# A change to a kernel

A Trainium2 kernel in raw Bass. Each change is traced through the code before it is run; then its result is given, and at the end why.

## The inputs

From the reference program:

~~~python
kernel_name = 'mk_conv_seq_d2_conv_nchw128_r2_e094ff'
~~~

The reference program's inputs, by name, type and shape:

~~~text
x: float32 [32, 64, 56, 56]
L0_conv_w1: float32 [64, 64, 3, 3]
L0_conv_gamma1: float32 [64]
L0_conv_beta1: float32 [64]
L0_conv_w2: float32 [64, 64, 3, 3]
L0_conv_gamma2: float32 [64]
L0_conv_beta2: float32 [64]
L1_conv_a: float32 [64]
L1_conv_b: float32 [64]
L1_conv_alpha_table: float32 [32, 8]
L1_conv_mix: float32 [64, 8]
L1_conv_id_gain: float32 [64]
L1_conv_bias: float32 [64]
~~~

## The kernel

This version passes the check below. Parts that the changes do not touch are left out, as marked.

~~~python
from contextlib import ExitStack
import concourse.bass as bass
from concourse import mybir
F32 = mybir.dt.float32
F16 = mybir.dt.float16
BF16 = mybir.dt.bfloat16
I32 = mybir.dt.int32
U16 = mybir.dt.uint16
ALU = mybir.AluOpType
ACT = mybir.ActivationFunctionType
AX = mybir.AxisListType
N, C, H, W = 32, 64, 56, 56
P = 2 * C
PAIRS = N // 2
PX = H * W
HP, WP = H + 2, W + 2
TAPS = 9
ROWS = 7
TILE = ROWS * W
TILES = 4
BANDS = 2
BAND = H // BANDS
EARLY_TILES = 2
EARLY_ROWS = ((0, 15), (27, 43))
LATE_ROWS = ((15, 27), (43, H))
HB = BAND + 2
COUNTS = 2 * TILES
BANK = 512
EPS = 1e-5
SPLIT = 64.0
K = 32
R = 8
CHUNK = PX // 2
CHUNKS = 2 * PAIRS
SUB = CHUNK // 4
QUADS = 4
TABLES = 5
STEPS = 16
CENTRES = STEPS + 1
T_ABS, T_CUBE, T_SQ, T_LIN, T_VAL = range(TABLES)
SIGN_QUADS = (1, 2, 3)
VECTOR_QUADS = (0,)
GROUP = 32
BUFS = 4
COPIES = 256
SHIFT = 192.0
POINT = 2.0 ** 25
TOP = 33 * POINT - 128
WIDEN = 256.0
GAMMA1, BETA1, GAMMA2, BETA2, SP_A, SP_B, ID_GAIN, BIAS, N_PAR = range(9)
(BN1_S, BN1_B, BN2_S, BN2_B, U_S, U_B, U_FLOOR, U_LO, U_HI, NEG_B2, AMP, INV_AMP, CELL_B,
 N_CST) = range(14)
def wait_past(eng, sem, count):
    if not isinstance(count, int) or count > 0:
        eng.wait_ge(sem, count)
# ... lines 56 to 60 left out
def convolutions(nc, sem, keep, wts, par_dram, mix_t, alpha_t, x, y1, y2):
    with ExitStack() as ctx:
        def sb(name, shape, dt=F32):
            return ctx.enter_context(nc.sbuf_tensor(name, shape, dt))
        xin = [sb(f"xin{b}", [P, PX]) for b in range(2)]
        split = [[sb(f"split{b}{part}", [P, HP * WP], F16) for part in range(2)] for b in range(2)]
        band_split = [[sb(f"band_split{b}{part}", [P, 2 * HB * WP], F16) for part in range(2)] for b in range(2)]
        halo = [sb(f"halo{b}", [P, 2 * W]) for b in range(2)]
        yout = [sb(f"yout{b}", [P, PX]) for b in range(2)]
        stats = sb("stats", [P, PAIRS * COUNTS, 6])
        mv = sb("mv", [P, 2])
        mean2 = sb("mean2", [P, 2])
        tmp = sb("tmp", [P, 8])
        raw = [sb(f"w_raw{n}", [P, TAPS * C]) for n in range(2)]
        below = [sb(f"w_below{n}", [P, TAPS * C]) for n in range(2)]
# ... lines 76 to 92 left out
        dhi = sb("dhi", [P, 2, TABLES, QUADS])
        dlo = sb("dlo", [P, 2, TABLES, QUADS])
        acc = ctx.enter_context(nc.psum_tensor("acc", [P, 2 * TILES, BANK], F32))
        ps_small = acc[:, 2 * TILES - 1, TILE:BANK]
        par, cst, avg, thr = keep["par"], keep["cst"], keep["avg"], keep["thr"]
        w_loaded = [sem(f"w_loaded{n}") for n in range(2)]
        small_loaded = sem("small_loaded")
# ... lines 100 to 103 left out
        early_hi = sem("early_hi_done")
        early_lo = sem("early_lo_done")
        halo_hi = sem("halo_hi_done")
        halo_lo = sem("halo_lo_done")
        w_chain = sem("w_chain")
        w_ready = sem("first_weights_ready")
# ... lines 110 to 114 left out
        tile_begun = sem("tile_begun")
        steps_ready = sem("steps_ready")
        chain = sem("table_chain")
        borders_clear = sem("borders_clear")
        band_borders_clear = sem("band_borders_clear")
        normed = sem("normed")
        hi_done = sem("hi_done")
        lo_done = sem("lo_done")
        tile_done = sem("tile_done")
        evacuated = sem("evacuated")
        counted = sem("counted")
        tail = sem("bn_chain")
        stats_ready = sem("stats_ready")
        mean_ready = sem("mean_ready")
        var_ready = sem("var_ready")
        root_ready = sem("root_ready")
        bn_ready = sem("bn_ready")
        spline_ready = sem("spline_constants_ready")
# ... lines 133 to 135 left out
        def inner(t, first, end):
            return t[:, :].rearrange("p (h w) -> p h w", h=HP)[:, 1 + first:1 + end, 1:W + 1]
        def rows(t, first, end):
            return t[:, :].rearrange("p (h w) -> p h w", h=H)[:, first:end, :]
        def pieces(g, conv):
            if isinstance(g, int) and g == 0:
                return [(True, first, end) for first, end in EARLY_ROWS] + [(False, first, end) for first, end in LATE_ROWS]
            return [(False, 0, H)]
        def late(g):
            return g + 2
        def lo_late(g, conv):
            return g + 2 if conv == 0 else PAIRS + 1 + 2 * (g - PAIRS + 1)
        def bands(t):
            return t[:, :].rearrange("p (r h w) -> p r h w", r=2, h=HB)
        def band_inner(t):
            return bands(t)[:, :, 1:1 + BAND, 1:W + 1]
        def halo_row(t, band):
            own = slice(band * C, (band + 1) * C)
            row = HB - 1 if band == 0 else 0
            return bands(t)[own, :, row, 1:W + 1]
        def halo_of(t, band):
            return t[band * C:(band + 1) * C, :].rearrange("p (r w) -> p r w", r=2)
# ... lines 158 to 163 left out
        def is_last(n):
            return n in (half_rounds - 1, 2 * half_rounds - 1)
        @block.sync
        def _(sp):
            for first, end in EARLY_ROWS:
                sp.dma_start(xin[0][:, first * W:end * W], x[0][:, first * W:end * W]).then_inc(early_loaded, 16)
            for half in range(2):
                sp.dma_start(raw[0][half * C:(half + 1) * C, :], wts[0]).then_inc(w_loaded[0], 16)
            for first, end in LATE_ROWS:
                sp.dma_start(xin[0][:, first * W:end * W], x[0][:, first * W:end * W]).then_inc(late_loaded, 16)
            sp.dma_start(xin[1][:, :], x[1]).then_inc(loaded[1], 16)
            for half in range(2):
                sp.dma_start(raw[1][half * C:(half + 1) * C, :], wts[1]).then_inc(w_loaded[1], 16)
                sp.dma_start(par[half * C:(half + 1) * C, :], par_dram).then_inc(small_loaded, 16)
                sp.dma_start(mix_sb[:, half * C:(half + 1) * C], mix_t).then_inc(small_loaded, 16)
# ... lines 179 to 224 left out
        def _(pool):
            done = [0]
            def link(ins):
                done[0] += 1
                ins.then_inc(pool_chain, 1)
                pool.wait_ge(pool_chain, done[0])
            link(pool.memset(avg[:, :], 0.0))
            for base in (0, -C, C):
                link(pool.affine_select(out=avg[:, :], in_=avg[:, :], compare_op=ALU.not_equal, fill=0.5,
                                        base=base, pattern=[[-1, P]], channel_multiplier=1))
            pool.memset(tmp[:, 7:8], 0.0).then_inc(averaging_ready, 1)
            link(pool.memset(ident4[:, :], 0.0))
            for g in range(4):
                link(pool.affine_select(out=ident4[:, :], in_=ident4[:, :], compare_op=ALU.not_equal, fill=1.0,
                                        base=-g * GROUP, pattern=[[-1, GROUP]], channel_multiplier=1))
            link(pool.memset(cst[:, CELL_B:CELL_B + 1], SHIFT - 0.5 + 2.0 ** -10))
            for q in range(QUADS):
                for g in range(4):
                    above = SHIFT + 1 + 2 * (4 * q + g)
                    link(pool.memset(thr[g * GROUP:(g + 1) * GROUP, q:q + 1],
                                     0.5 - above if q in SIGN_QUADS else above))
                    link(pool.memset(keep["above"][g * GROUP:(g + 1) * GROUP, q:q + 1], above))
            pool.wait_ge(w_loaded[1], 32)
            link(pool.tensor_scalar(below[1][:, :], raw[1][:, :], 0.0, None, ALU.is_lt))
            link(pool.tensor_scalar(signs[1][:, :], raw[1][:, :], 0.0, None, ALU.is_gt))
            link(pool.tensor_tensor(signs[1][:, :], signs[1][:, :], below[1][:, :], ALU.subtract))
            pool.wait_ge(w_chain, 2)
            for part in range(2):
                pool.tensor_scalar(keep["w"][1][part][:, :], signs[1][:, :], row_scale[:, part:part + 1],
                                   None, ALU.mult).then_inc(second_weights_ready, 1)
            pool.wait_ge(steps_ready, 1)
            for t in range(TABLES):
                for half in range(2):
                    for q in range(QUADS):
                        for part, d in enumerate((dhi, dlo)):
                            link(pool.tensor_scalar(keep["diag"][part][:, half, t, q, :], ident4[:, :],
                                                    d[:, half, t, q:q + 1], None, ALU.mult))
        @block.scalar
        def _(act):
            def hi_parts(g, b, i, conv):
                if not (isinstance(g, int) and g < 2):
                    act.wait_ge(tile_done, TILES * (g - 1))
                if conv == 1:
                    act.wait_ge(loaded[b], 16 * (half_rounds - 1 + b) + 48 * (i - half_rounds + 1))
                    normed_so_far = 2 * (g - PAIRS)
                    for t in (xin[b], halo[b]):
                        act.activation(t[:, :], t[:, :], ACT.Relu, bias=cst[:, BN1_B:BN1_B + 1],
                                       scale=cst[:, BN1_S:BN1_S + 1]).then_inc(normed, 1)
                    act.wait_ge(normed, normed_so_far + 2)
                    for band in range(BANDS):
                        act.activation(halo_row(band_split[b][0], band), halo_of(halo[b], band),
                                       ACT.Identity, scale=1.0 / SPLIT).then_inc(halo_hi, 1)
                    act.activation(band_inner(band_split[b][0]),
                                   xin[b][:, :].rearrange("p (r h w) -> p r h w", r=2, h=BAND),
                                   ACT.Identity, scale=1.0 / SPLIT).then_inc(hi_done, 1)
                    return
                for early, first, end in pieces(g, conv):
                    if early:
                        act.wait_ge(early_loaded, 32)
                    elif isinstance(g, int) and g == 0:
                        act.wait_ge(late_loaded, 32)
                    else:
                        act.wait_ge(loaded[b], 16 * i + 16 * b)
                    act.activation(inner(split[b][0], first, end), rows(xin[b], first, end),
                                   ACT.Identity, scale=1.0 / SPLIT).then_inc(early_hi if early else hi_done, 1)
            def evacuate(g, b, i, conv):
                wait_past(act, stored[b], 16 * i)
                wait_past(act, counted, COUNTS * (g - 1))
                for part in range(2):
                    act.wait_ge(tile_done, TILES * g + 2 * part + 2)
                    act.activation(yout[b][:, :].rearrange("p (r k x) -> p k r x", r=2, k=TILES)[:, 2 * part:2 * part + 2],
                                   acc[:, 4 * part:4 * part + 4, 0:TILE].rearrange("p (k r) x -> p k r x", r=2),
                                   ACT.Copy).then_inc(evacuated, 1)
            def convolve(conv):
                start = conv * half_rounds
                hi_parts(2 * start, 0, start, conv)
                def body(i, n):
                    hi_parts(2 * i + 1, 1, i, conv)
                    evacuate(2 * i, 0, i, conv)
                    if not is_last(n):
                        hi_parts(2 * i + 2, 0, i + 1, conv)
                    evacuate(2 * i + 1, 1, i, conv)
                rounds(act, conv, body)
                act.wait_ge(var_ready, conv + 1)
                act.activation(tmp[:, 2:3], tmp[:, 1:2], ACT.Sqrt).then_inc(root_ready, 1)
                act.wait_ge(bn_ready, conv + 1)
                if conv == 1:
                    act.wait_ge(spline_ready, 2)
            act.wait_ge(w_chain, 1)
            act.activation(tmp[:, 5:6], row_scale[:, 0:1], ACT.Identity)
            convolve(0)
            convolve(1)
        @block.vector
        def _(dve):
            count = {w_chain: 0, chain: 0, tail: 0}
            def link(ins, of):
                count[of] += 1
                ins.then_inc(of, 1)
                dve.wait_ge(of, count[of])
            for part, scale in enumerate((SPLIT, 1.0)):
                link(dve.memset(row_scale[:, part:part + 1], scale), w_chain)
            for t in (*split[0], *split[1]):
                image = t[:, :].rearrange("p (h w) -> p h w", h=HP)
                dve.memset(image[:, 0:HP:HP - 1, :], 0.0).then_inc(borders_clear, 1)
                dve.memset(image[:, 1:H + 1, 0:WP:WP - 1], 0.0).then_inc(borders_clear, 1)
            def clear_bands():
                for t in (*band_split[0], *band_split[1]):
                    for r in range(2):
                        image = bands(t)[:, r]
                        dve.memset(image[0:C, 0:1, 1:W + 1], 0.0).then_inc(band_borders_clear, 1)
                        dve.memset(image[C:P, HB - 1:HB, 1:W + 1], 0.0).then_inc(band_borders_clear, 1)
                        dve.memset(image[:, :, 0:WP:WP - 1], 0.0).then_inc(band_borders_clear, 1)
            dve.wait_ge(w_loaded[0], 32)
            link(dve.tensor_scalar(below[0][:, :], raw[0][:, :], 0.0, None, ALU.is_lt), w_chain)
            link(dve.scalar_tensor_tensor(out=signs[0][:, :], in0=raw[0][:, :], scalar=0.0, in1=below[0][:, :],
# ... lines 340 to 343 left out
            def lo_parts(g, b, conv):
                if conv == 1:
                    for band in range(BANDS):
                        dve.wait_ge(halo_hi, 2 * (g - PAIRS) + band + 1)
                        dve.scalar_tensor_tensor(out=halo_row(band_split[b][1], band),
                                                 in0=halo_row(band_split[b][0], band), scalar=-SPLIT,
                                                 in1=halo_of(halo[b], band), op0=ALU.mult,
                                                 op1=ALU.add).then_inc(halo_lo, 1)
                    dve.wait_ge(hi_done, late(g))
                    for r in range(2):
                        image = xin[b][:, r * CHUNK:(r + 1) * CHUNK].rearrange("p (h w) -> p h w", h=BAND)
                        dve.scalar_tensor_tensor(out=band_inner(band_split[b][1])[:, r],
                                                 in0=band_inner(band_split[b][0])[:, r], scalar=-SPLIT, in1=image,
                                                 op0=ALU.mult, op1=ALU.add).then_inc(lo_done, 1)
                    return
                for early, first, end in pieces(g, conv):
                    if early:
                        dve.wait_ge(early_hi, 1 + EARLY_ROWS.index((first, end)))
                    elif (first, end) in LATE_ROWS:
                        dve.wait_ge(hi_done, late(g) - 1 + LATE_ROWS.index((first, end)))
                    else:
                        dve.wait_ge(hi_done, late(g))
                    dve.scalar_tensor_tensor(out=inner(split[b][1], first, end), in0=inner(split[b][0], first, end),
                                             scalar=-SPLIT, in1=rows(xin[b], first, end), op0=ALU.mult,
                                             op1=ALU.add).then_inc(early_lo if early else lo_done, 1)
            def take_stats(g, b, base):
                for t in range(COUNTS):
                    part, r, k = t // 4, t // 2 % 2, t // 4 * 2 + t % 2
                    dve.wait_ge(evacuated, 2 * g + 1 + part)
                    own = slice((r * TILES + k) * TILE, (r * TILES + k + 1) * TILE)
                    dve.bn_stats(stats[:, bass.ds(COUNTS * (g - base) + t, 1), :], yout[b][:, own]).then_inc(counted, 1)
            def copy_table():
                dve.wait_ge(table_ready, 1)
                dve.tensor_copy(ctl[:, :, 2:K + 2],
                                ps_small[:, 0:3 * K].rearrange("p (l k) -> p l k", l=3)).then_inc(table_copied, 1)
            def normalised_tables():
                def col(c):
                    return cst[:, c:c + 1]
# ... lines 382 to 421 left out
                link(dve.tensor_tensor(keep["first"][:, :], keep["plain"][:, :], halves[:, :], ALU.add), chain)
# ... lines 423 to 431 left out
                def col(c):
                    return cst[:, c:c + 1]
# ... lines 434 to 444 left out
            def spline_constants():
                def col(c):
                    return cst[:, c:c + 1]
                t = tmp[:, 6:7]
                dve.wait_ge(bn_ready, 2)
                link(dve.tensor_scalar(col(NEG_B2), col(BN2_B), -1.0, None, ALU.mult), tail)
                link(dve.tensor_tensor(t, col(U_S), col(BN2_B), ALU.mult), tail)
                link(dve.tensor_tensor(col(U_B), t, col(U_FLOOR), ALU.add), tail)
                link(dve.tensor_tensor(t, par[:, ID_GAIN:ID_GAIN + 1], col(BN2_B), ALU.mult), tail)
                link(dve.tensor_tensor(t, t, par[:, BIAS:BIAS + 1], ALU.add), tail)
                link(dve.tensor_tensor(t, t, col(INV_AMP), ALU.mult), tail)
                for name in ("first", "plain"):
                    first = keep[name][:, T_VAL:T_VAL + 1]
                    dve.tensor_tensor(first, first, t, ALU.add).then_inc(spline_ready, 1)
                dve.wait_ge(spline_ready, 2)
            def norm(conv, s, gamma):
                dve.wait_ge(counted, (conv + 1) * PAIRS * COUNTS)
                dve.bn_aggr(mv[:, :], stats[:, :, :]).then_inc(stats_ready, 1)
                dve.wait_ge(mean_ready, conv + 1)
                link(dve.tensor_copy(mean2[:, :], ps_small[:, 96:98]), tail)
                link(dve.tensor_tensor(tmp[:, 0:1], mv[:, 0:1], mean2[:, 0:1], ALU.subtract), tail)
                link(dve.tensor_tensor(tmp[:, 0:1], tmp[:, 0:1], tmp[:, 0:1], ALU.mult), tail)
                link(dve.tensor_scalar(tmp[:, 0:1], tmp[:, 0:1], EPS, None, ALU.add), tail)
                dve.tensor_tensor(tmp[:, 1:2], tmp[:, 0:1], mean2[:, 1:2], ALU.add).then_inc(var_ready, 1)
                dve.wait_ge(root_ready, conv + 1)
                root, r, t = tmp[:, 2:3], tmp[:, 3:4], tmp[:, 4:5]
                link(dve.reciprocal(r, root), tail)
                link(dve.tensor_tensor(t, r, r, ALU.mult), tail)
                link(dve.tensor_tensor(t, t, tmp[:, 1:2], ALU.mult), tail)
                link(dve.tensor_scalar(t, t, -0.5, 1.5, ALU.mult, ALU.add), tail)
                link(dve.tensor_tensor(r, r, t, ALU.mult), tail)
                scale, bias = cst[:, s:s + 1], cst[:, s + 1:s + 2]
                link(dve.tensor_tensor(scale, r, par[:, gamma:gamma + 1], ALU.mult), tail)
                link(dve.tensor_tensor(t, mean2[:, 0:1], scale, ALU.mult), tail)
                dve.tensor_tensor(bias, par[:, gamma + 1:gamma + 2], t, ALU.subtract).then_inc(bn_ready, 1)
            for conv, (s, gamma) in enumerate(((BN1_S, GAMMA1), (BN2_S, GAMMA2))):
                base = conv * PAIRS
                lo_parts(base, 0, conv)
                def body(i, n):
                    lo_parts(2 * i + 1, 1, conv)
                    take_stats(2 * i, 0, base)
                    if n == half_rounds:
                        steps()
                    if n == 0:
                        copy_table()
                        normalised_tables()
                        clear_bands()
                    if not is_last(n):
                        lo_parts(2 * i + 2, 0, conv)
                    take_stats(2 * i + 1, 1, base)
                    if n == 0:
                        coefficients()
                    if n == half_rounds:
                        position_constants()
# ... lines 499 to 502 left out
        def _(pe):
            def spline_tables():
                pe.wait_ge(small_loaded, 13 * 16)
                pe.wait_ge(evacuated, 2)
                for l, mix in enumerate((mix_sb[:, :], mix_by_group[:, 0, :], mix_by_group[:, 1, :])):
                    mm = pe.matmul(ps_small[:, l * K:(l + 1) * K], mix, alpha_sb[:, :], start=True, stop=True)
                mm.then_inc(table_ready, 1)
            def conv_pair(g, b, weights, conv):
                apart = len(pieces(g, conv)) > 1
                if apart:
                    pe.wait_ge(early_lo, 2)
                else:
                    if conv == 1:
                        pe.wait_ge(halo_lo, 2 * (g - PAIRS) + 2)
                    pe.wait_ge(lo_done, lo_late(g, conv))
                with_tables = isinstance(g, int) and g == 1
                for k in range(TILES):
                    if apart and k == EARLY_TILES:
                        pe.wait_ge(lo_done, lo_late(g, conv))
                    if with_tables and k == 1:
                        spline_tables()
                    if with_tables and k == TILES - 1:
                        pe.wait_ge(table_copied, 1)
                    wait_past(pe, evacuated, 2 * (g - 1) + 1 + (k >= 2))
                    pe.sem_inc(tile_begun, 1)
                    for tap in range(TAPS):
                        dy, dx = divmod(tap, 3)
                        for part in range(2):
                            for r in range(2):
                                own = slice(r * C, (r + 1) * C)
                                for h in range(2):
                                    if conv == 0:
                                        first = h * BAND + k * ROWS + dy
                                        image = split[b][part][:, :].rearrange("p (h w) -> p h w", h=HP)
                                    else:
                                        first = k * ROWS + dy
                                        image = bands(band_split[b][part])[:, h]
                                    mm = pe.matmul(acc[h * C:(h + 1) * C, 2 * k + r, 0:TILE],
                                                   weights[part][own, tap * C:(tap + 1) * C],
                                                   image[own, first:first + ROWS, dx:dx + W],
                                                   start=(tap == 0 and part == 0),
                                                   stop=(tap == TAPS - 1 and part == 1))
                    mm.then_inc(tile_done, 1)
            pe.wait_ge(w_ready, 2)
            pe.wait_ge(borders_clear, 8)
            for conv in range(2):
                def body(i, n):
                    for b in range(2):
                        conv_pair(2 * i + b, b, keep["w"][conv], conv)
                rounds(pe, conv, body)
                pe.wait_ge(stats_ready, conv + 1)
                if conv == 0:
                    pe.wait_ge(band_borders_clear, 24)
                    pe.wait_ge(averaging_ready, 1)
                    pe.wait_ge(second_weights_ready, 2)
                pe.matmul(ps_small[:, 96:98], avg[:, :], mv[:, :], start=True, stop=True).then_inc(mean_ready, 1)
def spline(nc, sem, keep, y2, x, out):
    with ExitStack() as ctx:
        def sb(name, shape, dt=F32):
            return ctx.enter_context(nc.sbuf_tensor(name, shape, dt))
# ... lines 563 to 569 left out
        tab = [ctx.enter_context(nc.psum_tensor(f"tab{s}", [P, 4, BANK], F32)) for s in range(2)]
        cst, par, thr, first = keep["cst"], keep["par"], keep["thr"], keep["first"]
# ... lines 572 to 590 left out
        def cc(c):
            return cst[:, c:c + 1]
# ... lines 593 to 612 left out
        def _(sp):
            def part(t, i, b):
                return in_front(sp, t[2 * i + b // 2][:, (b % 2) * CHUNK:(b % 2 + 1) * CHUNK])
            def load(i, b):
                c = BUFS * i + b
                ysrc = part(y2, i, b)
                xsrc = part(x, i, b)
                before, free = in_front(sp, c - 1), in_front(sp, 16 * (i + b // BUFS))
                wait_past(sp, offset_ready, before)
                wait_past(sp, cell_ready, before)
                sp.dma_start(place[b % 2][:, :], ysrc).then_inc(y_loaded[b % 2], 16)
                wait_past(sp, stored[b % BUFS], free)
                sp.dma_start(lin[b % BUFS][:, :], xsrc).then_inc(x_loaded[b % BUFS], 16)
            def spread(i, b):
                c = BUFS * i + b
                made, used = in_front(sp, c + 1), in_front(sp, vector_masks(c - 2))
                used_signs = in_front(sp, sign_masks(c - 2))
                sp.wait_ge(cell_ready, made)
                wait_past(sp, mask_ready, used)
                wait_past(sp, sign_mask_ready, used_signs)
                first_two = isinstance(c, int) and c < 2
                for g in range(2 if first_two else 4):
                    for j in range(4):
                        sp.dma_start(cell4[b % 2][g * GROUP:(g + 1) * GROUP, j, :],
                                     cell[b % 2][j * GROUP:(j + 1) * GROUP, :]).then_inc(copied[b % 2], 16)
            def store(i, b):
                dst = part(out, i, b)
                made = in_front(sp, BUFS * i + b + 1)
                sp.wait_ge(whole, made)
                sp.dma_start(dst, lin[b % BUFS][:, :]).then_inc(stored[b % BUFS], 16)
            spread(0, 0)
            load(0, 2)
            spread(0, 1)
            def body(i, b, n):
                if exists(n, b - 1):
                    store(i, b - 1)
                if exists(n, b + 3):
                    load(i, b + 3)
                if exists(n, b + 2):
                    spread(i, b + 2)
            rounds(sp, body)
            store(CHUNKS // BUFS - 1, BUFS - 1)
            for b in range(BUFS):
                sp.wait_ge(stored[b], 16 * (CHUNKS // BUFS))
        @block.scalar
        def _(act):
            def position(i, b):
                act.wait_ge(sum_ready, BUFS * i + b + 1)
                act.activation(place[b % 2][:, :], lin[b % BUFS][:, :], ACT.Identity, bias=cc(U_B),
                               scale=cc(U_S)).then_inc(place_ready, 1)
            def cells(i, b):
                act.wait_ge(fixed_ready, BUFS * i + b + 1)
                wait_past(act, copied[b % 2], 256 * (2 * i + b // 2))
                upper = place[b % 2][:, :].bitcast(U16)[:, 1:2 * CHUNK:2]
                act.activation(cell[b % 2][:, :], upper, ACT.Identity, bias=cc(CELL_B),
                               scale=2.0 ** -9).then_inc(cell_ready, 1)
            def spread(i, b):
                act.wait_ge(cell_ready, BUFS * i + b + 1)
                for g in range(2, 4):
                    for j in range(4):
                        act.dma_start(cell4[b % 2][g * GROUP:(g + 1) * GROUP, j, :],
                                      cell[b % 2][j * GROUP:(j + 1) * GROUP, :]).then_inc(copied[b % 2], 16)
            def sides(i, b):
                c = BUFS * i + b
                act.wait_ge(offset_ready, c + 1)
                wait_past(act, cubes_ready, c)
                act.activation(side[:, :], offset[b % 2][:, :], ACT.Abs, scale=1 / POINT).then_inc(side_ready, 1)
            def sign_mask(i, b, q):
                act.wait_ge(copied[b % 2], 256 * (2 * i + b // 2 + 1))
                wait_past(act, table_ready, TABLES * (BUFS * i + b - 1))
                act.activation(mask[b % 2][q][:, :, :], cell4[b % 2][:, :, :], ACT.Sign,
                               bias=thr[:, q:q + 1]).then_inc(sign_mask_ready, 1)
            position(0, 0)
            cells(0, 0)
            spread(0, 0)
            position(0, 1)
            cells(0, 1)
            spread(0, 1)
            sides(0, 0)
            def body(i, b, n):
                following, after = exists(n, b + 1), exists(n, b + 2)
                if after:
                    position(i, b + 2)
                if following:
                    sign_mask(i, b + 1, SIGN_QUADS[0])
                if after:
                    cells(i, b + 2)
                if following:
                    sign_mask(i, b + 1, SIGN_QUADS[1])
                    sign_mask(i, b + 1, SIGN_QUADS[2])
                    sides(i, b + 1)
            rounds(act, body)
# ... lines 705 to 806 left out
        def _(pe):
            def table(i, b, t):
                c = BUFS * i + b
                wait_past(pe, table_used, TABLES * c + t - 1)
                for q in range(QUADS):
                    if t == 0 and isinstance(c, int) and c == 0:
                        pe.wait_ge(mask_ready, q + 1)
                    elif t == 0 and q in SIGN_QUADS:
                        pe.wait_ge(sign_mask_ready, sign_masks(c - 1) + SIGN_QUADS.index(q) + 1)
                    elif t == 0:
                        pe.wait_ge(mask_ready, vector_masks(c - 1) + VECTOR_QUADS.index(q) + 1)
                    for sub in range(4):
                        for part in range(2):
                            for j in range(4):
                                mm = pe.matmul(tab[(b + t) % 2][j * GROUP:(j + 1) * GROUP, sub, 0:SUB],
                                               keep["diag"][part][:, j % 2, t, q, :],
                                               mask[b % 2][q][:, j, sub * SUB:(sub + 1) * SUB],
                                               start=(q == 0 and part == 0),
                                               stop=(q == QUADS - 1 and part == 1))
                mm.then_inc(table_ready, 1)
            def body(i, b, n):
                for t in range(TABLES):
                    table(i, b, t)
            for i in range(CHUNKS // BUFS):
                for b in range(BUFS):
                    body(i, b, i)
def build(nc, x, w1, w2, par_dram, mix_t, alpha_t, out):
    y1 = nc.dram_tensor("y1_scratch", (PAIRS, P, PX), F32).ap()
    y2 = nc.dram_tensor("y2_scratch", (PAIRS, P, PX), F32).ap()
    x_pairs = x.rearrange("(j a) c h w -> j (a c) (h w)", a=2)
    out_pairs = out.rearrange("(j a) c h w -> j (a c) (h w)", a=2)
    with ExitStack() as ctx:
        def sb(name, shape, dt=F32):
            return ctx.enter_context(nc.sbuf_tensor(name, shape, dt))
        def sem(name):
            return ctx.enter_context(nc.semaphore(name))
        keep = {
            "par": sb("par_sb", [P, N_PAR]),
            "cst": sb("cst", [P, N_CST]),
            "avg": sb("avg", [P, P]),
            "thr": sb("thr", [P, QUADS]),
            "first": sb("first", [P, TABLES]),
# ... lines 849 to 859 left out
def kernel(x, L0_conv_w1, L0_conv_gamma1, L0_conv_beta1, L0_conv_w2, L0_conv_gamma2, L0_conv_beta2,
# ... lines 861 to 874 left out
    args = [nc.dram_tensor("in_" + name, a.shape, F32, kind="ExternalInput").ap() for name, a in arrays.items()]
    out = nc.dram_tensor("out", (N, C, H, W), F32, kind="ExternalOutput").ap()
# ... lines 877 to 880 left out
~~~

## The check

Each version is built for the chip and then run in the instruction-level simulator with its race detector on. The run must end, and the outputs must be finite and agree with the reference within bounds. A version can fail by a data race, a semaphore race, a deadlock, NaN or inf, wrong values, a read of memory that it has not written, or a refusal by the build. The simulator fills memory that was never written with NaN and refuses most reads of bytes that still belong to an earlier tile. The race detector takes semaphore waits and drains, with what follows from them, as order. Queue order serves between TensorE's matmuls and transposes, except in the row-tile case below; on another engine it does not order a compute instruction's write after an earlier compute instruction's read, whatever the distance. It also counts as data races, when nothing orders them, two engines on one PSUM bank and 32-partition quadrant, reads included; two matmuls from different row tiles of one tiling mode into one bank and quadrant; and two Pool instructions in which different Q7 cores both read or both write the same 16 partitions, the cores being counted from each operand's start partition. A wait on an engine's compute instruction covers its earlier compute instructions. Most reads of SBUF or PSUM bytes last written under another tensor's name are refused, padding included.

## Change 1, to the kernel above

~~~diff
--- before.py
+++ after.py
@@ -23,6 +23,7 @@
 EARLY_TILES = 2
 EARLY_ROWS = ((0, 15), (27, 43))
 LATE_ROWS = ((15, 27), (43, H))
+BAND_PIECES = ((0, 15), (15, BAND))
 HB = BAND + 2
 COUNTS = 2 * TILES
 BANK = 512
@@ -69,6 +70,10 @@
         yout = [sb(f"yout{b}", [P, PX]) for b in range(2)]
         stats = sb("stats", [P, PAIRS * COUNTS, 6])
         mv = sb("mv", [P, 2])
+        most = sb("mean_var_of_most", [P, 2])
+        most_scaled = sb("scaled_mean_var_of_most", [P, 2])
+        rest = sb("mean_var_of_rest", [P, 2])
+        apart2 = sb("between", [P, 2])
         mean2 = sb("mean2", [P, 2])
         tmp = sb("tmp", [P, 8])
         raw = [sb(f"w_raw{n}", [P, TAPS * C]) for n in range(2)]
@@ -118,6 +123,8 @@
         borders_clear = sem("borders_clear")
         band_borders_clear = sem("band_borders_clear")
         normed = sem("normed")
+        band_early_hi = sem("early_band_hi_done")
+        band_early_lo = sem("early_band_lo_done")
         hi_done = sem("hi_done")
         lo_done = sem("lo_done")
         tile_done = sem("tile_done")
@@ -141,6 +148,8 @@
             if isinstance(g, int) and g == 0:
                 return [(True, first, end) for first, end in EARLY_ROWS] + [(False, first, end) for first, end in LATE_ROWS]
             return [(False, 0, H)]
+        def split_up(g, conv):
+            return isinstance(g, int) and g == conv * PAIRS
         def late(g):
             return g + 2
         def lo_late(g, conv):
@@ -167,8 +176,6 @@
         def _(sp):
             for first, end in EARLY_ROWS:
                 sp.dma_start(xin[0][:, first * W:end * W], x[0][:, first * W:end * W]).then_inc(early_loaded, 16)
-            for half in range(2):
-                sp.dma_start(raw[0][half * C:(half + 1) * C, :], wts[0]).then_inc(w_loaded[0], 16)
             for first, end in LATE_ROWS:
                 sp.dma_start(xin[0][:, first * W:end * W], x[0][:, first * W:end * W]).then_inc(late_loaded, 16)
             sp.dma_start(xin[1][:, :], x[1]).then_inc(loaded[1], 16)
@@ -244,6 +251,17 @@
                     link(pool.memset(thr[g * GROUP:(g + 1) * GROUP, q:q + 1],
                                      0.5 - above if q in SIGN_QUADS else above))
                     link(pool.memset(keep["above"][g * GROUP:(g + 1) * GROUP, q:q + 1], above))
+            cleared = [0]
+            def clear(region):
+                cleared[0] += 1
+                pool.memset(region, 0.0).then_inc(band_borders_clear, 1)
+                pool.wait_ge(band_borders_clear, cleared[0])
+            for t in (*band_split[0], *band_split[1]):
+                for r in range(2):
+                    image = bands(t)[:, r]
+                    clear(image[0:C, 0:1, 1:W + 1])
+                    clear(image[C:P, HB - 1:HB, 1:W + 1])
+                    clear(image[:, :, 0:WP:WP - 1])
             pool.wait_ge(w_loaded[1], 32)
             link(pool.tensor_scalar(below[1][:, :], raw[1][:, :], 0.0, None, ALU.is_lt))
             link(pool.tensor_scalar(signs[1][:, :], raw[1][:, :], 0.0, None, ALU.is_gt))
@@ -259,14 +277,33 @@
                         for part, d in enumerate((dhi, dlo)):
                             link(pool.tensor_scalar(keep["diag"][part][:, half, t, q, :], ident4[:, :],
                                                     d[:, half, t, q:q + 1], None, ALU.mult))
+        def x_bands(b, first, end):
+            return xin[b][:, :].rearrange("p (r h w) -> p r h w", r=2, h=BAND)[:, :, first:end]
+        def split_bands(b, part, first, end):
+            return band_inner(band_split[b][part])[:, :, first:end]
         @block.scalar
         def _(act):
+            def first_bands(b):
+                for early, (first, end) in zip((True, False), BAND_PIECES):
+                    for t in (x_bands(b, first, end), halo[b][:, :]) if early else (x_bands(b, first, end),):
+                        act.activation(t, t, ACT.Relu, bias=cst[:, BN1_B:BN1_B + 1],
+                                       scale=cst[:, BN1_S:BN1_S + 1]).then_inc(normed, 1)
+                    act.wait_ge(normed, 2 if early else 3)
+                    if early:
+                        for band in range(BANDS):
+                            act.activation(halo_row(band_split[b][0], band), halo_of(halo[b], band),
+                                           ACT.Identity, scale=1.0 / SPLIT).then_inc(halo_hi, 1)
+                    act.activation(split_bands(b, 0, first, end), x_bands(b, first, end), ACT.Identity,
+                                   scale=1.0 / SPLIT).then_inc(band_early_hi if early else hi_done, 1)
             def hi_parts(g, b, i, conv):
                 if not (isinstance(g, int) and g < 2):
                     act.wait_ge(tile_done, TILES * (g - 1))
                 if conv == 1:
                     act.wait_ge(loaded[b], 16 * (half_rounds - 1 + b) + 48 * (i - half_rounds + 1))
-                    normed_so_far = 2 * (g - PAIRS)
+                    if split_up(g, conv):
+                        first_bands(b)
+                        return
+                    normed_so_far = 2 * (g - PAIRS) + 1
                     for t in (xin[b], halo[b]):
                         act.activation(t[:, :], t[:, :], ACT.Relu, bias=cst[:, BN1_B:BN1_B + 1],
                                        scale=cst[:, BN1_S:BN1_S + 1]).then_inc(normed, 1)
@@ -310,6 +347,8 @@
                 act.wait_ge(bn_ready, conv + 1)
                 if conv == 1:
                     act.wait_ge(spline_ready, 2)
+            for half in range(2):
+                act.dma_start(raw[0][half * C:(half + 1) * C, :], wts[0]).then_inc(w_loaded[0], 16)
             act.wait_ge(w_chain, 1)
             act.activation(tmp[:, 5:6], row_scale[:, 0:1], ACT.Identity)
             convolve(0)
@@ -327,13 +366,6 @@
                 image = t[:, :].rearrange("p (h w) -> p h w", h=HP)
                 dve.memset(image[:, 0:HP:HP - 1, :], 0.0).then_inc(borders_clear, 1)
                 dve.memset(image[:, 1:H + 1, 0:WP:WP - 1], 0.0).then_inc(borders_clear, 1)
-            def clear_bands():
-                for t in (*band_split[0], *band_split[1]):
-                    for r in range(2):
-                        image = bands(t)[:, r]
-                        dve.memset(image[0:C, 0:1, 1:W + 1], 0.0).then_inc(band_borders_clear, 1)
-                        dve.memset(image[C:P, HB - 1:HB, 1:W + 1], 0.0).then_inc(band_borders_clear, 1)
-                        dve.memset(image[:, :, 0:WP:WP - 1], 0.0).then_inc(band_borders_clear, 1)
             dve.wait_ge(w_loaded[0], 32)
             link(dve.tensor_scalar(below[0][:, :], raw[0][:, :], 0.0, None, ALU.is_lt), w_chain)
             link(dve.scalar_tensor_tensor(out=signs[0][:, :], in0=raw[0][:, :], scalar=0.0, in1=below[0][:, :],
@@ -349,6 +381,15 @@
                                                  in0=halo_row(band_split[b][0], band), scalar=-SPLIT,
                                                  in1=halo_of(halo[b], band), op0=ALU.mult,
                                                  op1=ALU.add).then_inc(halo_lo, 1)
+                    if split_up(g, conv):
+                        for early, (first, end) in zip((True, False), BAND_PIECES):
+                            dve.wait_ge(band_early_hi if early else hi_done, 1 if early else late(g))
+                            for r in range(2):
+                                dve.scalar_tensor_tensor(out=split_bands(b, 1, first, end)[:, r],
+                                                         in0=split_bands(b, 0, first, end)[:, r], scalar=-SPLIT,
+                                                         in1=x_bands(b, first, end)[:, r], op0=ALU.mult,
+                                                         op1=ALU.add).then_inc(band_early_lo if early else lo_done, 1)
+                        return
                     dve.wait_ge(hi_done, late(g))
                     for r in range(2):
                         image = xin[b][:, r * CHUNK:(r + 1) * CHUNK].rearrange("p (h w) -> p h w", h=BAND)
@@ -366,6 +407,16 @@
                     dve.scalar_tensor_tensor(out=inner(split[b][1], first, end), in0=inner(split[b][0], first, end),
                                              scalar=-SPLIT, in1=rows(xin[b], first, end), op0=ALU.mult,
                                              op1=ALU.add).then_inc(early_lo if early else lo_done, 1)
+            def take_last_stats(g, base):
+                for t in range(COUNTS):
+                    k, r = divmod(t, 2)
+                    dve.wait_ge(tile_done, TILES * g + k + 1)
+                    dve.bn_stats(stats[:, COUNTS * (g - base) + t, :], acc[:, 2 * k + r, 0:TILE]).then_inc(counted, 1)
+            def most_of_stats(conv):
+                dve.wait_ge(counted, (conv * PAIRS + PAIRS - 1) * COUNTS)
+                link(dve.bn_aggr(most[:, :], stats[:, 0:(PAIRS - 1) * COUNTS, :]), tail)
+                link(dve.tensor_scalar(most_scaled[:, :], most[:, :], 1 - 1 / PAIRS, None, ALU.mult), tail)
+                link(dve.tensor_scalar(most_scaled[:, 1:2], most_scaled[:, 1:2], EPS, None, ALU.add), tail)
             def take_stats(g, b, base):
                 for t in range(COUNTS):
                     part, r, k = t // 4, t // 2 % 2, t // 4 * 2 + t % 2
@@ -447,36 +498,44 @@
                     return cst[:, c:c + 1]
                 t = tmp[:, 6:7]
                 dve.wait_ge(bn_ready, 2)
+                link(dve.scalar_tensor_tensor(out=col(U_B), in0=col(U_S), scalar=col(BN2_B), in1=col(U_FLOOR),
+                                              op0=ALU.mult, op1=ALU.add), tail)
                 link(dve.tensor_scalar(col(NEG_B2), col(BN2_B), -1.0, None, ALU.mult), tail)
-                link(dve.tensor_tensor(t, col(U_S), col(BN2_B), ALU.mult), tail)
-                link(dve.tensor_tensor(col(U_B), t, col(U_FLOOR), ALU.add), tail)
-                link(dve.tensor_tensor(t, par[:, ID_GAIN:ID_GAIN + 1], col(BN2_B), ALU.mult), tail)
-                link(dve.tensor_tensor(t, t, par[:, BIAS:BIAS + 1], ALU.add), tail)
-                link(dve.tensor_tensor(t, t, col(INV_AMP), ALU.mult), tail)
+                link(dve.scalar_tensor_tensor(out=t, in0=par[:, ID_GAIN:ID_GAIN + 1], scalar=col(BN2_B),
+                                              in1=par[:, BIAS:BIAS + 1], op0=ALU.mult, op1=ALU.add), tail)
                 for name in ("first", "plain"):
                     first = keep[name][:, T_VAL:T_VAL + 1]
-                    dve.tensor_tensor(first, first, t, ALU.add).then_inc(spline_ready, 1)
+                    dve.scalar_tensor_tensor(out=first, in0=t, scalar=col(INV_AMP), in1=first, op0=ALU.mult,
+                                             op1=ALU.add).then_inc(spline_ready, 1)
                 dve.wait_ge(spline_ready, 2)
             def norm(conv, s, gamma):
                 dve.wait_ge(counted, (conv + 1) * PAIRS * COUNTS)
-                dve.bn_aggr(mv[:, :], stats[:, :, :]).then_inc(stats_ready, 1)
+                link(dve.bn_aggr(rest[:, :], stats[:, (PAIRS - 1) * COUNTS:PAIRS * COUNTS, :]), tail)
+                gap, square = apart2[:, 0:1], apart2[:, 1:2]
+                link(dve.tensor_tensor(gap, rest[:, 0:1], most[:, 0:1], ALU.subtract), tail)
+                link(dve.scalar_tensor_tensor(out=mv[:, :], in0=rest[:, :], scalar=1 / PAIRS, in1=most_scaled[:, :],
+                                              op0=ALU.mult, op1=ALU.add), tail)
+                link(dve.scalar_tensor_tensor(out=square, in0=gap, scalar=(PAIRS - 1) / PAIRS ** 2, in1=gap,
+                                              op0=ALU.mult, op1=ALU.mult), tail)
+                dve.tensor_tensor(mv[:, 1:2], mv[:, 1:2], square, ALU.add).then_inc(stats_ready, 1)
                 dve.wait_ge(mean_ready, conv + 1)
-                link(dve.tensor_copy(mean2[:, :], ps_small[:, 96:98]), tail)
-                link(dve.tensor_tensor(tmp[:, 0:1], mv[:, 0:1], mean2[:, 0:1], ALU.subtract), tail)
-                link(dve.tensor_tensor(tmp[:, 0:1], tmp[:, 0:1], tmp[:, 0:1], ALU.mult), tail)
-                link(dve.tensor_scalar(tmp[:, 0:1], tmp[:, 0:1], EPS, None, ALU.add), tail)
-                dve.tensor_tensor(tmp[:, 1:2], tmp[:, 0:1], mean2[:, 1:2], ALU.add).then_inc(var_ready, 1)
+                dve.wait_ge(stats_ready, conv + 1)
+                var, minus_mean = tmp[:, 1:2], mean2[:, 0:1]
+                link(dve.tensor_tensor(tmp[:, 0:1], mv[:, 0:1], ps_small[:, 96:97], ALU.subtract), tail)
+                dve.scalar_tensor_tensor(out=var, in0=tmp[:, 0:1], scalar=tmp[:, 0:1], in1=ps_small[:, 97:98],
+                                         op0=ALU.mult, op1=ALU.add).then_inc(var_ready, 1)
+                link(dve.tensor_scalar(minus_mean, ps_small[:, 96:97], -1.0, None, ALU.mult), tail)
                 dve.wait_ge(root_ready, conv + 1)
+                dve.wait_ge(var_ready, conv + 1)
                 root, r, t = tmp[:, 2:3], tmp[:, 3:4], tmp[:, 4:5]
                 link(dve.reciprocal(r, root), tail)
-                link(dve.tensor_tensor(t, r, r, ALU.mult), tail)
-                link(dve.tensor_tensor(t, t, tmp[:, 1:2], ALU.mult), tail)
+                link(dve.scalar_tensor_tensor(out=t, in0=r, scalar=var, in1=r, op0=ALU.mult, op1=ALU.mult), tail)
                 link(dve.tensor_scalar(t, t, -0.5, 1.5, ALU.mult, ALU.add), tail)
-                link(dve.tensor_tensor(r, r, t, ALU.mult), tail)
                 scale, bias = cst[:, s:s + 1], cst[:, s + 1:s + 2]
-                link(dve.tensor_tensor(scale, r, par[:, gamma:gamma + 1], ALU.mult), tail)
-                link(dve.tensor_tensor(t, mean2[:, 0:1], scale, ALU.mult), tail)
-                dve.tensor_tensor(bias, par[:, gamma + 1:gamma + 2], t, ALU.subtract).then_inc(bn_ready, 1)
+                link(dve.scalar_tensor_tensor(out=scale, in0=r, scalar=t, in1=par[:, gamma:gamma + 1],
+                                              op0=ALU.mult, op1=ALU.mult), tail)
+                dve.scalar_tensor_tensor(out=bias, in0=minus_mean, scalar=scale, in1=par[:, gamma + 1:gamma + 2],
+                                         op0=ALU.mult, op1=ALU.add).then_inc(bn_ready, 1)
             for conv, (s, gamma) in enumerate(((BN1_S, GAMMA1), (BN2_S, GAMMA2))):
                 base = conv * PAIRS
                 lo_parts(base, 0, conv)
@@ -488,10 +547,13 @@
                     if n == 0:
                         copy_table()
                         normalised_tables()
-                        clear_bands()
                     if not is_last(n):
                         lo_parts(2 * i + 2, 0, conv)
-                    take_stats(2 * i + 1, 1, base)
+                    if is_last(n):
+                        most_of_stats(conv)
+                        take_last_stats(2 * i + 1, base)
+                    else:
+                        take_stats(2 * i + 1, 1, base)
                     if n == 0:
                         coefficients()
                     if n == half_rounds:
@@ -507,43 +569,65 @@
                 for l, mix in enumerate((mix_sb[:, :], mix_by_group[:, 0, :], mix_by_group[:, 1, :])):
                     mm = pe.matmul(ps_small[:, l * K:(l + 1) * K], mix, alpha_sb[:, :], start=True, stop=True)
                 mm.then_inc(table_ready, 1)
-            def conv_pair(g, b, weights, conv):
-                apart = len(pieces(g, conv)) > 1
-                if apart:
+            def taps(b, weights, conv, k, parts):
+                for tap in range(TAPS):
+                    dy, dx = divmod(tap, 3)
+                    for part in parts:
+                        for r in range(2):
+                            own = slice(r * C, (r + 1) * C)
+                            for h in range(2):
+                                if conv == 0:
+                                    first = h * BAND + k * ROWS + dy
+                                    image = split[b][part][:, :].rearrange("p (h w) -> p h w", h=HP)
+                                else:
+                                    first = k * ROWS + dy
+                                    image = bands(band_split[b][part])[:, h]
+                                mm = pe.matmul(acc[h * C:(h + 1) * C, 2 * k + r, 0:TILE],
+                                               weights[part][own, tap * C:(tap + 1) * C],
+                                               image[own, first:first + ROWS, dx:dx + W],
+                                               start=(tap == 0 and part == 0),
+                                               stop=(tap == TAPS - 1 and part == 1))
+                return mm
+            def opening_pair(g, b, weights, conv):
+                if conv == 0:
+                    pe.wait_ge(w_ready, 1)
+                    pe.wait_ge(early_hi, 2)
+                else:
+                    pe.wait_ge(halo_hi, 2)
+                    pe.wait_ge(band_early_hi, 1)
+                for k in range(EARLY_TILES):
+                    wait_past(pe, evacuated, 2 * (g - 1) + 1)
+                    pe.sem_inc(tile_begun, 1)
+                    taps(b, weights, conv, k, (0,))
+                if conv == 0:
+                    pe.wait_ge(w_ready, 2)
                     pe.wait_ge(early_lo, 2)
                 else:
-                    if conv == 1:
-                        pe.wait_ge(halo_lo, 2 * (g - PAIRS) + 2)
-                    pe.wait_ge(lo_done, lo_late(g, conv))
+                    pe.wait_ge(halo_lo, 2)
+                    pe.wait_ge(band_early_lo, 2)
+                for k in range(EARLY_TILES):
+                    taps(b, weights, conv, k, (1,)).then_inc(tile_done, 1)
+                pe.wait_ge(lo_done, lo_late(g, conv))
+                for k in range(EARLY_TILES, TILES):
+                    wait_past(pe, evacuated, 2 * (g - 1) + 2)
+                    pe.sem_inc(tile_begun, 1)
+                    taps(b, weights, conv, k, range(2)).then_inc(tile_done, 1)
+            def conv_pair(g, b, weights, conv):
+                if split_up(g, conv):
+                    opening_pair(g, b, weights, conv)
+                    return
+                if conv == 1:
+                    pe.wait_ge(halo_lo, 2 * (g - PAIRS) + 2)
+                pe.wait_ge(lo_done, lo_late(g, conv))
                 with_tables = isinstance(g, int) and g == 1
                 for k in range(TILES):
-                    if apart and k == EARLY_TILES:
-                        pe.wait_ge(lo_done, lo_late(g, conv))
                     if with_tables and k == 1:
                         spline_tables()
                     if with_tables and k == TILES - 1:
                         pe.wait_ge(table_copied, 1)
                     wait_past(pe, evacuated, 2 * (g - 1) + 1 + (k >= 2))
                     pe.sem_inc(tile_begun, 1)
-                    for tap in range(TAPS):
-                        dy, dx = divmod(tap, 3)
-                        for part in range(2):
-                            for r in range(2):
-                                own = slice(r * C, (r + 1) * C)
-                                for h in range(2):
-                                    if conv == 0:
-                                        first = h * BAND + k * ROWS + dy
-                                        image = split[b][part][:, :].rearrange("p (h w) -> p h w", h=HP)
-                                    else:
-                                        first = k * ROWS + dy
-                                        image = bands(band_split[b][part])[:, h]
-                                    mm = pe.matmul(acc[h * C:(h + 1) * C, 2 * k + r, 0:TILE],
-                                                   weights[part][own, tap * C:(tap + 1) * C],
-                                                   image[own, first:first + ROWS, dx:dx + W],
-                                                   start=(tap == 0 and part == 0),
-                                                   stop=(tap == TAPS - 1 and part == 1))
-                    mm.then_inc(tile_done, 1)
-            pe.wait_ge(w_ready, 2)
+                    taps(b, weights, conv, k, range(2)).then_inc(tile_done, 1)
             pe.wait_ge(borders_clear, 8)
             for conv in range(2):
                 def body(i, n):
~~~

### Trace

1. The hunks, in order.
- `BAND_PIECES`: rows (0,15) and (15,28).
- New SBUF tensors `most`, `most_scaled`, `rest`, `apart2`, each [128,2] fp32.
- New semaphores `band_early_hi`, `band_early_lo`.
- `split_up` is true for g=0 (conv 0) and g=16 (conv 1).
- The two `raw[0]` loads leave SP (`w_loaded[0]`).
- Pool clears the `band_split` borders, chained on `band_borders_clear`.
- `first_bands` on ScalarE: `xin`, `halo`, `band_split[b][0]`, `normed`, `halo_hi`, `band_early_hi`, `hi_done`; `normed_so_far` gains 1.
- The `raw[0]` loads are issued from ScalarE.
- `clear_bands` leaves VectorE.
- `lo_parts` gets a split path: `band_early_lo`, `lo_done`.
- `take_last_stats` reads `acc` banks 0-7; `most_of_stats` aggregates `stats[0:120]`.
- `spline_constants` and `norm` are rewritten: `mv`, `tmp`, `mean2`, `ps_small` (bank 7).
- The VectorE loop uses the new functions when `is_last(n)`.
- TensorE: `taps`, `opening_pair`, `w_ready` waits moved.

2. `rounds` and `half_rounds` are left out. The printed `conv * half_rounds` with pairs `2 * i + b` and `base = conv * PAIRS` gives half_rounds = 8, so the last pairs are g=15 and g=31.

3. Weight loads: two DMAs add 16 each to `w_loaded[0]`, and VectorE still has `dve.wait_ge(w_loaded[0], 32)`, the full total. ScalarE issues them before `act.wait_ge(w_chain, 1)`, so no cycle forms.

4. Pool clears: 4 tensors × 2 images × 3 regions = 24, matching `pe.wait_ge(band_borders_clear, 24)`. Do two Pool writes from different cores overlap unordered? `pool.wait_ge(band_borders_clear, cleared[0])` follows every memset, which orders them. The operands are SBUF. ScalarE's first `band_split` write follows `bn_ready`, hence `mean_ready`, hence TensorE's wait for 24.

5. Opening pair, g=0. Tiles k=0,1 read padded rows 0..15 (h=0) and 28..43 (h=1), which are image rows up to 14 and 27..42, inside `EARLY_ROWS`. Part 0 waits on `early_hi` 2, part 1 on `early_lo` 2, tiles 2 and 3 on `lo_done` 2. `pe.wait_ge(borders_clear, 8)` stays. The increments of `w_ready` are left out. `start` is set at tap 0, part 0 in banks 0-3; each group owns bank 2k+r on partitions h·64..h·64+63, so no later `start` clears an open group's bits. Row tiles r=0 and r=1 write different banks. `tile_done` and `tile_begun` still gain 4.

6. Opening pair, g=16, counts. `normed`: 2 after the early piece, 3 after the late one; g=17 waits for 2·1+1+2 = 5, g=31 for 33, both reached by two increments per pair. `hi_done`: 17 after g=15, 18 after the late piece, and `late(16)` = 18. `lo_done`: 17 after g=15, plus 2 late increments = 19, and `lo_late(16,1)` = 16+1+2 = 19. `band_early_lo` reaches 2, `halo_hi` and `halo_lo` reach 2. Tiles 0,1 read band rows 0..15: border or halo row 0 plus inner rows 0..14, the early piece. The late in-place Relu touches rows 15..27, disjoint from what VectorE reads after `band_early_hi` 1. All counts agree.

7. `take_last_stats`, g=15. VectorE runs `dve.wait_ge(tile_done, TILES * g + k + 1)` and then reads `acc[:, 2 * k + r, 0:TILE]`: 61 for banks 0,1; 62 for banks 2,3; 63 for banks 4,5; 64 for banks 6,7. Against TensorE this is sound: the tile in progress writes other banks, and pair 16 comes after `pe.wait_ge(stats_ready, 1)`.

8. Does ScalarE still read those banks? `evacuate(2 * i + 1, 1, i, conv)` is unchanged and reads `acc[:, 4 * part:4 * part + 4, 0:TILE]` on all 128 partitions: banks 0-3 after `tile_done` 62, banks 4-7 after 64. Is there an order either way?
- ScalarE after VectorE: `wait_past(act, counted, COUNTS * (g - 1))` is 112, the stats through pair 13. The new reads give increments 121..128. `wait_past(act, stored[b], 16 * i)` is 112, an earlier store of `yout[1]`. In the passing code increments 121..128 followed `evacuated` 31, so no unchanged wait ahead of this evacuation can depend on them.
- VectorE after ScalarE: the replaced `take_stats(15)` carried `dve.wait_ge(evacuated, 2 * g + 1 + part)`, values 31 and 32. Both waits are gone. The last one left is 30, in `take_stats(14)`. `most_of_stats` waits on `counted` 120 and `tail` only.

The Trainium skill, PSUM — Partial Sum Buffer, states that two engines on one bank and quadrant collide even when both only read, and that a ScalarE read with a VectorE read was measured to do so. The check counts this pair as a data race. Bank 0 is the first such pair; all eight banks are affected, and g=31 repeats it.

9. What else hung on the removed waits? `pe.matmul(ps_small[:, 96:98], ...)` writes bank 7 after `stats_ready`. That used to follow `counted` 128 and thereby `evacuated` 32. Now the newest `evacuated` value TensorE has seen is 2·14+1+1 = 30, and `stats_ready` carries only 30 as well. The bank 7 write, and VectorE's reads of `ps_small[:, 96:97]` and `[:, 97:98]`, are therefore unordered with ScalarE's read of banks 4-7. This is a second conflict of the same kind, later than step 8. The tap matmuls of pair 16 are covered by `wait_past(pe, evacuated, ...)` at 31 and 32.

10. Values in `norm`. Every count covers 392 elements, so the weights 15/16 and 1/16 and the between-term 15/256·gap² give the pooled mean and variance. EPS is added once in `most_scaled[:, 1:2]` and survives `avg`, whose two entries of 0.5 sum to 1. `t` = r·var·r, `scale` = r·t·gamma, `bias` = −mean·scale + beta match the old lines. `most`, `most_scaled`, `rest` and `apart2` are each written under their own name through `link` before being read. Bank 2k+r holds what `yout` block r·4+k would hold, so the statistics cover the same data.

11. Orders and operands in `norm`. The unlinked write of `var` is followed by `dve.wait_ge(var_ready, conv + 1)` ahead of its VectorE reader, and that of `mv[:, 1:2]` by `dve.wait_ge(stats_ready, conv + 1)`. Each new instruction has at most one PSUM tensor input, and all operands start at partition 0. `spline_constants` computes the same three expressions in fused form, the first two linked on `tail`. SBUF growth is four tiny tensors.

12. Weighing. The printed lines show no refusal, no count mismatch and no cycle before pair 15. The fault of step 8 is a missing order, present on every schedule, and is met at the end of the first convolution, ahead of the bank 7 conflict of step 9. The run is expected to stop there with a data race between VectorE's `bn_stats` and ScalarE's Copy on the banks of `acc`.

Verdict before the run: it fails with a data race (chance of passing: 4 in 100).

### Result

The version failed with a data race.

~~~text
PsumBankConflict: PSUM bank conflict (core 0): Activation READ(acc) and the earlier DVE READ(acc) both use PSUM bank 0, partitions 0-31, and nothing orders them: the earlier instruction is DVE instruction #186 and engine Activation is only synchronized with DVE instructions through #174.
Prior Instruction I-1152 : DVE BNStats wait:S[tile_done]>=61 out=[dt.float32@stats_set+720:[[768, 128], [1, 6]]] in=[dt.float32@acc_set:[[4096, 128], [1, 392]]]  update:S[counted]++1
Current Instruction I-659 : ACT Activation wait:S[tile_done]>=62 out=[dt.float32@yout1_set:[[3136, 128], [392, 2], [1568, 2], [1, 392]]] in=[dt.float32@acc_set:[[4096, 128], [512, 4], [1, 392]], 0, 1, 0] func=ActivationFunctionType.Copy  update:S[evacuated]++1
~~~

## Trying a fix

Steps 8 and 9 found it: DVE #186 is `bn_stats` on bank 0 at `tile_done` 61, and Activation, at 62, knows DVE only through #174. The Copy must wait for `counted` 124 and 128, which keeps the early statistics; the bank 7 matmul must wait for `evacuated` 32.

~~~diff
--- before.py
+++ after.py
@@ -325,9 +325,11 @@
                     act.activation(inner(split[b][0], first, end), rows(xin[b], first, end),
                                    ACT.Identity, scale=1.0 / SPLIT).then_inc(early_hi if early else hi_done, 1)
-            def evacuate(g, b, i, conv):
+            def evacuate(g, b, i, conv, last=False):
                 wait_past(act, stored[b], 16 * i)
                 wait_past(act, counted, COUNTS * (g - 1))
                 for part in range(2):
                     act.wait_ge(tile_done, TILES * g + 2 * part + 2)
+                    if last:
+                        act.wait_ge(counted, COUNTS * g + 4 * part + 4)
                     act.activation(yout[b][:, :].rearrange("p (r k x) -> p k r x", r=2, k=TILES)[:, 2 * part:2 * part + 2],
                                    acc[:, 4 * part:4 * part + 4, 0:TILE].rearrange("p (k r) x -> p k r x", r=2),
@@ -341,5 +343,5 @@
                     if not is_last(n):
                         hi_parts(2 * i + 2, 0, i + 1, conv)
-                    evacuate(2 * i + 1, 1, i, conv)
+                    evacuate(2 * i + 1, 1, i, conv, is_last(n))
                 rounds(act, conv, body)
                 act.wait_ge(var_ready, conv + 1)
@@ -640,4 +642,5 @@
                     pe.wait_ge(averaging_ready, 1)
                     pe.wait_ge(second_weights_ready, 2)
+                pe.wait_ge(evacuated, 2 * PAIRS * (conv + 1))
                 pe.matmul(ps_small[:, 96:98], avg[:, :], mv[:, :], start=True, stop=True).then_inc(mean_ready, 1)
 def spline(nc, sem, keep, y2, x, out):
~~~

Each half of the last Copy now follows the four `bn_stats` on its banks: 124 and 128 for g=15, 252 and 256 for g=31. TensorE writes bank 7 after `evacuated` 32 or 64, and VectorE reads it after `mean_ready`. No cycle appears, since `take_last_stats` waits only on `tile_done` and pair 15 needs only `evacuated` 30. The remaining risk is a fault hidden later, in the split opening of g=16 or the rewritten constants, or in left-out lines. Chance of passing: 87 in 100.

The patched version passed the check.

The check reports no fault in the patched version, which was not run on a chip. The two `counted` waits cure the race and keep statistics taken from `acc`. Given up are the overlap of each last Copy with the `bn_stats` of its own banks, and a mean matmul free of the evacuation: it now waits for both halves. That added wait rests on step 9, since no run tested it alone.

## Why change 1 failed

The Trainium skill, PSUM — Partial Sum Buffer, gives the rule: two engines on one bank and quadrant collide even when both only read, raising `PSUM_COLLISION` and mostly returning wrong data. A chip would be harmed whenever the reads overlap in time (not run). Before the change, `take_stats` read `yout` in SBUF after `evacuated`, which left the tile columns of `acc` ScalarE as their only reader.

The trace in hindsight. Steps 8 and 9 decided it and hold: step 8 compared ScalarE's wait on `counted` with the new increments and named bank 0, and step 9 followed what else had hung on the removed waits. Step 2 inferred half_rounds = 8 with `rounds` left out; the waits in the message confirm g=15 as the last pair. Step 5 left the increments of `w_ready` unseen, and the patched version passes with those waits unchanged. The bank 7 conflict of step 9 was not reported, because the run stopped earlier, and the patch closed it before the next run.

To carry over. When a change makes a second engine read a PSUM tile directly instead of its SBUF copy, check that a semaphore orders the new reader against the engine that still evacuates the same bank and quadrant, although both only read. List also the waits that left with the replaced code, since later PSUM accesses may have been ordered through them.
